# A change to a kernel

A Trainium2 kernel in raw Bass. Each change is traced through the code before it is run; then its result is given, and at the end why.

## The inputs

From the reference program:

~~~python
kernel_name = 'mk_gps_d1_gnn_r32_79edb9'
~~~

The reference program's inputs, by name, type and shape:

~~~text
x: float32 [3125, 256]
src: int32 [53125]
dst: int32 [53125]
L0_gnn_W: float32 [256, 256]
L0_gnn_b: float32 [256]
L0_gnn_gamma: float32 [256]
L0_gnn_beta: float32 [256]
L0_mix_w_qkv: float32 [256, 768]
L0_mix_b_qkv: float32 [768]
L0_mix_norm_g: float32 [256]
L0_mix_norm_b: float32 [256]
L0_mix_w_fc1: float32 [256, 768]
L0_mix_b_fc1: float32 [768]
L0_mix_w_fc2: float32 [768, 256]
L0_mix_b_fc2: float32 [256]
L0_ffn_Wr: float32 [256, 8]
L0_ffn_br: float32 [8]
L0_ffn_ln_g: float32 [8, 256]
L0_ffn_ln_b: float32 [8, 256]
L0_ffn_W1: float32 [8, 256, 1024]
L0_ffn_b1: float32 [8, 1024]
L0_ffn_W2: float32 [8, 1024, 256]
L0_ffn_b2: float32 [8, 256]
~~~

## The kernel

This version passes the check below. Parts that the changes do not touch are left out, as marked.

~~~python
from contextlib import ExitStack, contextmanager
import concourse.bass as bass
from concourse import mybir
F32 = mybir.dt.float32
BF16 = mybir.dt.bfloat16
F16 = mybir.dt.float16
I32 = mybir.dt.int32
U32 = mybir.dt.uint32
ALU = mybir.AluOpType
ACT = mybir.ActivationFunctionType
AX_X = mybir.AxisListType.X
RMAX = bass.bass_isa.ReduceOp.max
P = 128
EPS = 1e-5
CHUNK = 5
GT = 8
UP = 256.0
PARTS = ((0, 0), (0, 1), (1, 0))
SLOTS = 4
def held(eng, passed, sem, value):
    eng.wait_ge(sem, value)
    if not isinstance(value, int):
        eng.sem_inc(passed, 1)
class Chain:
    def __init__(self, eng, sem, passed):
        self.eng, self.sem, self.passed = eng, sem, passed
        self.base = 0
        self.n = 0
    def __call__(self, ins):
        ins.then_inc(self.sem, 1)
        self.n += 1
        held(self.eng, self.passed, self.sem, self.base + self.n)
    @contextmanager
    def loop(self, trips, per):
        start = self.n
        with self.eng.Fori(0, trips) as i:
            self.base, self.n = i * per + start, 0
            yield i
            assert self.n == per, (self.n, per)
        self.base, self.n = 0, start + trips * per
def gps_layer(nc, x, src, dst, gW, gb, ggamma, gbeta, wqkv, bqkv, ng, nb, wfc1, bfc1, wfc2, bfc2,
              Wr, br, lng, lnb, W1, b1, W2, b2, out):
    N, D = x.shape
    NE = src.shape[0]
    E, _, H = W1.shape
    HID = wfc1.shape[1]
    K = D // P
    KM = HID // P
    KH = H // P
    T = -(-N // P)
    LAST = N - (T - 1) * P
    NC = T // CHUNK
    G = -(-NE // (P * GT))
    EG = P * GT
    EL = NE - (G - 1) * EG
    EROW, EREM = EL // GT, EL % GT
    HI = 32
    PAD_DST = P * HI + P - 1
    TOPK = 2
    HD = 64
    SCALE = float(HD) ** -0.5
    W = TOPK * N // P + E
    WC = K * H + KH * D
    EARLY = 1
    assert T == NC * CHUNK and D == K * P and 2 * T + 2 == G and G % SLOTS == 0 and G // 2 == T + 1
    table = nc.dram_tensor("h_table", (T * P, D), F32).ap()
    slots = nc.dram_tensor("slot_rows", ((W + 1) * P, D), F32).ap()
    yrows = nc.dram_tensor("expert_rows", (W * P, D), F32).ap()
    with ExitStack() as ctx:
        ctx.enter_context(nc.allow_non_contiguous_dma("index lists of eight edges a partition"))
        def sb(name, shape, dt=F32):
            return ctx.enter_context(nc.sbuf_tensor(name, shape, dt))
        def sem(name):
            return ctx.enter_context(nc.semaphore(name))
        wall = sb("wall", [P, E * WC])
        acc = sb("acc", [P, T + 1, D])
        xn = sb("xn", [P, T, D])
        cursor = [EARLY * WC]
        def room(cols):
            a = cursor[0]
            cursor[0] += cols
            assert cursor[0] <= E * WC
            return wall[:, a:a + cols]
# ... lines 84 to 112 left out
        NV = 2 * K + KM + K + 2 * E * K + E * KH
# ... lines 114 to 121 left out
        ident = sb("ident", [P, P])
# ... lines 123 to 127 left out
        before = sb("before", [P, P])
        ones = sb("ones", [P, P])
        zeros = room(512)
        gb_b = sb("gb_b", [P, D])
        gg_b = sb("gg_b", [P, D])
        gbe_b = sb("gbe_b", [P, D])
        wr_s = sb("wr_s", [P, K, E])
        br_s = sb("br_s", [1, E])
# ... lines 136 to 146 left out
        wide_f = sb("wide_f", [P, 1])
# ... lines 148 to 151 left out
        dinv = sb("dinv", [P, T])
        st = sb("st", [P, T, 6])
        small = sb("small", [P, 4, T])
        mean = sb("mean", [P, T])
        var = sb("var", [P, T])
        std = sb("std", [P, T])
        rstd = sb("rstd", [P, T])
        x2s = sb("x2s", [P, CHUNK, D])
        xre = sb("xre", [P, CHUNK, D])
        x2T = sb("x2T", [P, K, P])
        lg = sb("lg", [P, T, E])
        pr = sb("pr", [P, T, E])
        m1 = sb("m1", [P, T, E])
# ... lines 165 to 183 left out
        def late(cols):
            a = c2[0]
            c2[0] += cols
            assert c2[0] <= (T + 1) * D
            return acc_flat[:, a:a + cols]
# ... lines 189 to 199 left out
        bank = [ctx.enter_context(nc.psum_tensor(f"bank{i}", [P, 512], F32)) for i in range(8)]
        w1e = wall[:, :].rearrange("p (e c) -> p e c", e=E)
        wpair = wall[:, :].bitcast(F16).rearrange("p (n h) -> p n h", h=2)
        NFC = (K * HID + KM * D) // 1024
        CC = 1024
        split_hi = [xre[:, 2 * b:2 * b + 2, :].rearrange("p u d -> p (u d)").bitcast(F16) for b in range(2)]
        passed = sem("passed")
        cleared = sem("cleared")
        iotas = sem("iotas")
# ... lines 209 to 217 left out
        dve_step = sem("dve_step")
# ... lines 219 to 224 left out
        var_ready = sem("var_ready")
        std_ready = sem("std_ready")
# ... lines 227 to 257 left out
        aggregated = sem("aggregated")
# ... lines 259 to 266 left out
        fc1_lo = sem("fc1_lo")
        fc2_ps = sem("fc2_ps")
        mix_added = sem("mix_added")
        xre_in = sem("xre_in")
        xre_used = sem("xre_used")
        x2_ready = sem("x2_ready")
        x2T_ps = sem("x2T_ps")
        x2T_ready = sem("x2T_ready")
        lg_ps = sem("lg_ps")
        lg_ready = sem("lg_ready")
        rt_dve = sem("routing_dve")
        rt_act = sem("routing_act")
        rt_pe = sem("routing_pe")
        pos_ready = sem("pos_ready")
# ... lines 281 to 299 left out
        picked = [sem(f"picked{c}") for c in range(NC)]
        out_ready = sem("out_ready")
        out_stored = sem("out_stored")
        NW = 5
        block = ctx.enter_context(nc.Block())
        @block.sync
        def _(sp):
            sp.wait_ge(cleared, 4)
            sp.dma_start(xn[:, 0:T - 1, :], x[0:(T - 1) * P, :].rearrange("(t p) d -> p t d", p=P)).then_inc(x_in, 16)
            sp.dma_start(xn[0:LAST, T - 1, :], x[(T - 1) * P:N, :]).then_inc(x_in, 16)
            for buf, vec in ((dst_i, dst), (src_i[:, :], src)):
                v = buf[:, 0:G * GT].rearrange("p (g j) -> p g j", j=GT)
                sp.dma_start(v[:, 0:G - 1, :], vec[0:(G - 1) * EG].rearrange("(g p j) -> p g j", p=P, j=GT)).then_inc(edges_in, 16)
                sp.dma_start(v[0:EROW, G - 1, :], vec[(G - 1) * EG:(G - 1) * EG + EROW * GT].rearrange("(p j) -> p j", j=GT)).then_inc(edges_in, 16)
                sp.dma_start(v[EROW:EROW + 1, G - 1, 0:EREM], vec[NE - EREM:NE].rearrange("(p j) -> p j", p=1)).then_inc(edges_in, 16)
            sp.dma_start(gW_s, gW.rearrange("(k p) n -> p k n", p=P)).then_inc(weights_in, 16)
            sp.dma_start(wqkv_s, wqkv.rearrange("(k p) n -> p k n", p=P)).then_inc(weights_in, 16)
            sp.dma_start(wfc1_s, wfc1.rearrange("(k p) n -> p k n", p=P)).then_inc(weights_in, 16)
            sp.dma_start(wfc2_s, wfc2.rearrange("(k p) n -> p k n", p=P)).then_inc(weights_in, 16)
            sp.dma_start(wr_s[:, :, :], Wr.rearrange("(k p) n -> p k n", p=P)).then_inc(weights_in, 16)
            def load_expert(e, done):
                sp.dma_start(w1e[:, e, 0:K * H].rearrange("p (k n) -> p k n", k=K),
                             W1[e].rearrange("(k p) n -> p k n", p=P)).then_inc(done, 16)
                sp.dma_start(w1e[:, e, K * H:WC].rearrange("p (k n) -> p k n", k=KH),
                             W2[e].rearrange("(k p) n -> p k n", p=P)).then_inc(done, 16)
            for e in range(EARLY):
                load_expert(e, early_in)
            sp.wait_ge(consts, 1)
            sp.dma_start(slots.rearrange("(w p) d -> p w d", p=P),
                         zeros[:, 0:D].unsqueeze(1).to_broadcast([P, W + 1, D])).then_inc(slots_zeroed, 16)
            for c in range(NC):
                sp.wait_ge(table_ready, c + 1)
                sp.dma_start(table[c * CHUNK * P:(c + 1) * CHUNK * P, :].rearrange("(t p) d -> p t d", p=P),
                             acc[:, c * CHUNK:(c + 1) * CHUNK, :]).then_inc(table_stored, 16)
            sp.wait_ge(aggregated, 1)
            sp.wait_ge(mix_added, T + 1)
            sp.wait_ge(idx_ready, G + 1)
            sp.wait_ge(slots_zeroed, 16)
            for e in range(EARLY, E):
                load_expert(e, late_in)
            for c in range(NC):
                if c:
                    sp.wait_ge(xre_used, c)
                a = c * CHUNK
                n = CHUNK if c < NC - 1 else CHUNK - 1
                sp.dma_start(xre[:, 0:n, :], x[a * P:(a + n) * P, :].rearrange("(t p) d -> p t d", p=P)).then_inc(xre_in, 16)
                if c == NC - 1:
                    sp.dma_start(xre[0:LAST, CHUNK - 1, :], x[(T - 1) * P:N, :]).then_inc(xre_in, 16)
            sp.wait_ge(rows_routed, 16 * TOPK * T)
            sp.sem_inc(xe_transposed, 1)
            with sp.Fori(0, W) as w:
                held(sp, passed, xe_transposed, w + 1)
                sp.dma_start(xe, slots[bass.ts(w, P), :]).then_inc(xe_in, 16)
                e = sp.value_load(tile_e[0:1, bass.ds(w, 1)], min_val=0, max_val=E - 1)
                held(sp, passed, y_ready, w + 1)
                sp.dma_start(b2t[:, w % 2, :], b2[e, :].partition_broadcast(P)).then_inc(bias_in, 16)
            sp.wait_ge(xe_transposed, W + 1)
            sp.dma_start(xe, slots[W * P:(W + 1) * P, :]).then_inc(xe_in, 16)
            for c in range(NC):
                a = c * CHUNK
                n = CHUNK if c < NC - 1 else CHUNK - 1
                sp.wait_ge(out_ready, c + 1)
                sp.dma_start(out[a * P:(a + n) * P, :].rearrange("(t p) d -> p t d", p=P), xn[:, a:a + n, :]).then_inc(out_stored, 16)
            sp.dma_start(out[(T - 1) * P:N, :], xn[0:LAST, T - 1, :]).then_inc(out_stored, 16)
            sp.wait_ge(out_stored, 16 * (NC + 1))
        @block.gpsimd
        def _(pool):
            g = nc.gpsimd
            g.memset(xn[:, T - 1, :], 0.0).then_inc(cleared, 1)
            g.memset(dst_i[:, (G - 1) * GT:], PAD_DST).then_inc(cleared, 1)
            g.memset(src_i[:, (G - 1) * GT:], 0).then_inc(cleared, 1)
            g.memset(xre[:, CHUNK - 1, :], 0.0).then_inc(cleared, 1)
            g.iota(iota_i, pattern=[[1, P]], base=0, channel_multiplier=0).then_inc(iotas, 1)
            g.iota(iotap_i[:, :], pattern=[[0, 1]], base=0, channel_multiplier=1).then_inc(iotas, 1)
            g.memset(acc[:, T, :], 0.0).then_inc(cleared, 1)
            pool.wait_ge(extremes, 1)
            g.partition_all_reduce(gall[:, :, :].rearrange("p a g -> p (a g)"), gm[:, :, :].rearrange("p a g -> p (a g)"), P, RMAX).then_inc(extremes_all, 1)
            pool.sem_inc(halves_summed, 2 * SLOTS)
            pool.wait_ge(edges_in, 96)
            g.tensor_copy(idx_s[0][:, :], src_i[:, 0:GT]).then_inc(idx_ready, 1)
            pool.wait_ge(table_stored, 16 * NC)
            def gather(g_, slot, turn_before):
                held(pool, passed, halves_summed, 2 * g_ + 2)
                held(pool, passed, idx_ready, g_ + 1)
                for j in range(GT):
                    g.indirect_dma_start(ring[:, slot * GT + j, :], None, table,
                                         bass.IndirectOffsetOnAxis(ap=idx_s[slot][:, j:j + 1].bitcast(U32), axis=0)).then_inc(gathered[slot], 16)
                    if j == GT // 2 - 1:
                        if turn_before is not None:
                            held(pool, passed, gathered[slot - 1], turn_before * (16 * GT))
                            pool.sem_inc(groups_ready, 1)
                        g.tensor_copy(idx_s[(slot + 1) % SLOTS][:, :], src_i[:, bass.ds((g_ + 1) * GT, GT)]).then_inc(idx_ready, 1)
            gather(0, 0, None)
            TURNS = (G - 1) // SLOTS
# ... lines 394 to 396 left out
            for g_ in range(SLOTS * TURNS + 1, G):
                gather(g_, g_ % SLOTS, TURNS + 1)
            pool.wait_ge(gathered[(G - 1) % SLOTS], G // SLOTS * (16 * GT))
            pool.sem_inc(groups_ready, 1)
            pool.wait_ge(windows_known, 1)
            wide = pool.value_load(wide_i[0:1, 0:1], min_val=0, max_val=1)
            with pool.If(wide):
                pool.wait_ge(groups_added, G + 1)
                g.dma_start(acc[:, 0:T, :], table.rearrange("(t p) d -> p t d", p=P)).then_inc(wide_reloaded, 16)
                pool.wait_ge(idx_ready, G + 1)
                pool.sem_inc(wide_summed, 1)
                with pool.Fori(0, G) as q:
                    held(pool, passed, wide_summed, q * T + 1)
                    g.tensor_copy(idx_s[0][:, :], src_i[:, bass.ds(q * GT, GT)]).then_inc(wide_idx, 1)
                    held(pool, passed, wide_idx, q + 1)
                    for j in range(GT):
                        g.indirect_dma_start(ring[:, j, :], None, table,
                                             bass.IndirectOffsetOnAxis(ap=idx_s[0][:, j:j + 1].bitcast(U32), axis=0)).then_inc(wide_gathered, 16)
            pool.wait_ge(pos_ready, 1)
            pool.wait_ge(slots_zeroed, 16)
            for t in range(T):
                n = P if t < T - 1 else LAST
                for j in range(TOPK):
                    g.indirect_dma_start(slots, bass.IndirectOffsetOnAxis(ap=pos_i[0:n, j, t:t + 1].bitcast(U32), axis=0),
                                         acc[0:n, t, :], None).then_inc(rows_routed, 16)
            with pool.Fori(0, W) as w:
                held(pool, passed, y_ready, w + (TOPK + 1))
                g.dma_start(yrows[bass.ts(w, P), :], ys).then_inc(y_stored, 16)
            pool.wait_ge(y_stored, 16 * W)
            for t in range(T):
                n = P if t < T - 1 else LAST
                for j, y in enumerate((y1, y2)):
                    g.indirect_dma_start(y[0:n, t, :], None, yrows,
                                         bass.IndirectOffsetOnAxis(ap=pos_i[0:n, j, t:t + 1].bitcast(U32), axis=0)).then_inc(picked[t // CHUNK], 16)
        @block.scalar
        def _(act):
# ... lines 433 to 437 left out
            act.dma_start(vrow[VB1:VB1 + E * KH, :], b1.rearrange("e (k p) -> (e k) p", p=P)).then_inc(vrows_in, 16)
            act.dma_start(bqkv_s[0:1, :], bqkv.unsqueeze(0)).then_inc(rows_in, 16)
            act.dma_start(bfc2_s[0:1, :], bfc2.unsqueeze(0)).then_inc(rows_in, 16)
            act.dma_start(br_s[:, :], br.unsqueeze(0)).then_inc(rows_in, 16)
            for buf, vec in ((gb_b, gb), (gg_b, ggamma), (gbe_b, gbeta)):
                act.dma_start(buf[:, :], vec.partition_broadcast(P)).then_inc(bcast_in, 16)
            act.wait_ge(vcol_ps, 1)
            s.activation(vcol[:, :], bank[7][:, 0:NV], ACT.Copy).then_inc(vcol_ok, 1)
            act.wait_ge(wT_ps, 1)
            s.activation(gWT, bank[6][:, :].rearrange("p (k n) -> p k n", k=K), ACT.Copy).then_inc(wT_ok, 1)
            act.wait_ge(wT_ps, 2)
            s.activation(wqT, bank[7][:, :].rearrange("p (k n) -> p k n", k=K), ACT.Copy).then_inc(wT_ok, 1)
            for c in range(NC):
                act.wait_ge(var_ready, c + 1)
                s.activation(std[:, c * CHUNK:(c + 1) * CHUNK], var[:, c * CHUNK:(c + 1) * CHUNK], ACT.Sqrt).then_inc(std_ready, 1)
            act.wait_ge(ln1_done, NC)
            act.wait_ge(cleared, 5)
            act.wait_ge(weights_in, 80)
            for c in range(NFC):
                a = slice(c * CC, (c + 1) * CC)
                if c:
                    act.wait_ge(fc_split, c)
                s.activation(wfc_hi[0], wfc[:, a], ACT.Copy, scale=UP).then_inc(fc_hi, 1)
                act.wait_ge(fc_lo, c + 1)
                s.activation(wfc_pair[:, a, 0], wfc_hi[0], ACT.Copy).then_inc(fc_split, 1)
            act.sem_inc(xs_used, 1)
            with act.Fori(0, T) as t:
                held(act, passed, xs_used, t + 1)
                s.activation(xs, xn[:, t, :], ACT.Copy).then_inc(xs_ready, 1)
                held(act, passed, xT_ps, t + 1)
                s.activation(xT_s, bank[2][:, 0:D].rearrange("p (k n) -> p k n", k=K), ACT.Copy).then_inc(xT_ready, 1)
                held(act, passed, h_ps, t + 1)
                s.activation(acc[:, t, :], bank[4][:, 0:D], ACT.Copy).then_inc(h_ready, 1)
            act.wait_ge(var_ready, NC + 1)
            s.activation(std[:, :], var[:, :], ACT.Sqrt).then_inc(std_ready, 1)
            act.wait_ge(sm_pe, 1)
# ... lines 474 to 486 left out
            with act.Fori(0, T) as t:
                s.activation(xs, xn[:, t, :], ACT.Copy).then_inc(xs_ready, 1)
                held(act, passed, xT_ps, t + (T + 1))
                s.activation(xT_s, bank[2][:, 0:D].rearrange("p (k n) -> p k n", k=K), ACT.Copy).then_inc(xT_ready, 1)
            act.wait_ge(var_ready, NC + 2)
            s.activation(std[:, :], var[:, :], ACT.Sqrt).then_inc(std_ready, 1)
            def mixer_activate(t):
                held(act, passed, fc1_ps, t + 1)
                held(act, passed, fc1_lo, t + 1)
                for m in range(KM):
                    ins = s.activation(h1_f[:, m * P:(m + 1) * P], bank[2 + m // 4][:, m % 4 * P:(m % 4 + 1) * P], ACT.Gelu,
                                       bias=vcol[:, VF1 + m:VF1 + m + 1], scale=1.0 / UP)
                ins.then_inc(fc1_act, 1)
                held(act, passed, fc1_act, t + 1)
            mixer_activate(0)
            s.activation(h1[0], h1_f, ACT.Copy).then_inc(fc1_hi, 1)
            with act.Fori(0, T - 1) as i:
                mixer_activate(i + 1)
                held(act, passed, fc2_ps, i + 1)
                s.activation(h1[0], h1_f, ACT.Copy).then_inc(fc1_hi, 1)
            for c in range(NC):
                for b in range(3):
                    act.wait_ge(var_ready, NC + 3 + 3 * c + b)
                    s.activation(std[:, 0:CHUNK], var[:, 0:CHUNK], ACT.Sqrt).then_inc(std_ready, 1)
                for u in range(CHUNK):
                    t = c * CHUNK + u
                    act.wait_ge(x2T_ps, t + 1)
                    s.activation(x2T[:, :, :], bank[2][:, 0:D].rearrange("p (k n) -> p k n", k=K), ACT.Copy).then_inc(x2T_ready, 1)
                    act.wait_ge(lg_ps, t + 1)
                    s.activation(lg[:, t, :], bank[4][:, 0:E], ACT.Copy).then_inc(lg_ready, 1)
            act.wait_ge(rt_dve, 1)
            s.activation(pr[:, :, :], lg[:, :, :], ACT.Exp).then_inc(rt_act, 1)
            act.wait_ge(early_in, 32 * EARLY)
            act.wait_ge(late_in, 32 * (E - EARLY))
            act.sem_inc(split_low, 1)
            with act.Fori(0, E * WC // CC // 2) as i:
                for b in range(2):
                    c = 2 * i + b
                    s.activation(split_hi[b], wall[:, bass.ts(c, CC)], ACT.Copy, scale=UP).then_inc(split_cast, 1)
                for b in range(2):
                    c = 2 * i + b
                    held(act, passed, split_low, c + 2)
                    s.activation(wpair[:, bass.ts(c, CC), 0], split_hi[b], ACT.Copy).then_inc(weights_split, 1)
                held(act, passed, weights_split, 2 * i + 2)
            b1_cols = vcol[:, VB1:VB1 + E * KH].rearrange("p (e k) -> p e k", k=KH)
            act.wait_ge(rows_routed, 16 * TOPK * T)
            act.sem_inc(hidden_lo, 1)
            def activate(w):
                e = act.value_load(tile_e[0:1, bass.ds(w, 1)], min_val=0, max_val=E - 1)
                s.activation(bcol, b1_cols[:, e, :], ACT.Copy).then_inc(act_step, 1)
                held(act, passed, act_step, w + 1)
                held(act, passed, up_done, w + 1)
                held(act, passed, hidden_lo, w + 1)
                for m in range(KH):
                    ins = s.activation(h_f[:, m * P:(m + 1) * P], bank[m // 4][:, m % 4 * P:(m % 4 + 1) * P], ACT.Gelu,
                                       bias=bcol[:, m:m + 1], scale=1.0 / UP)
                ins.then_inc(activated, 1)
                held(act, passed, activated, w + 1)
# ... lines 545 to 551 left out
        def _(pe):
            t_ = nc.tensor
            mm = t_.matmul
            def blocks(bk, n=K):
                return bank[bk][:, 0:n * P].rearrange("p (k n) -> p k n", k=n)
# ... lines 557 to 573 left out
            def histogram(b):
                for h in range(2):
                    held(pe, passed, onehot_made, 2 * b + h + 1)
                    for j in range(GT):
                        ins = mm(bank[1][:, HI:2 * HI], hot_lo[h][:, j, :], hot_hi[h][:, j, :], start=False, stop=False, skip_group_check=True)
                    ins.then_inc(onehot_used, 1)
# ... lines 580 to 633 left out
            def group(g):
                held(pe, passed, groups_ready, g + 1)
                held(pe, passed, groups_added, g + 1)
                half = GT // 2
                for h in range(2):
                    held(pe, passed, hot_ready, 2 * g + h + 1)
                    for j in range(half):
                        ins = mm(bank[0][:, 0:D], hot[h][:, j, :], ring[:, g % SLOTS * GT + (h * half + j), :],
                                 start=(h == 0 and j == 0), stop=(h == 1 and j == half - 1))
                    ins.then_inc(halves_summed, 1)
# ... lines 644 to 660 left out
            def mixer_up(t):
                held(pe, passed, hn_ready, t + 1)
                for k in range(K):
                    ins = t_.transpose(bank[4][:, k * P:(k + 1) * P], hn_s[:, k * P:(k + 1) * P], ident[:, :])
                ins.then_inc(hnT_ps, 1)
            def mixer_hidden(t):
                held(pe, passed, hnT_ready, t + 1)
                if not isinstance(t, int) or t > 0:
                    held(pe, passed, fc1_act, t)
                for m in range(KM):
                    n = 0
                    for k in range(K):
                        for wh, xh in PARTS:
                            n += 1
                            ins = mm(bank[2 + m // 4][:, m % 4 * P:(m % 4 + 1) * P], fc1_pair[:, k, m * P:(m + 1) * P, wh],
                                     hnT[xh][:, k * P:(k + 1) * P], start=(n == 1), stop=(n == K * len(PARTS)))
                ins.then_inc(fc1_ps, 1)
            def mixer_down(t):
                held(pe, passed, fc1_lo, t + 2)
                held(pe, passed, mix_added, t + 1)
                for m in range(KM):
                    for wh, xh in PARTS:
                        mm(bank[5][:, 0:D], h1[xh][:, m * P:(m + 1) * P], fc2_pair[:, m, :, wh], start=(m == 0 and wh == 0 and xh == 0), stop=False)
                mm(bank[5][:, 0:D], ones[0:1, :], bfc2_s[0:1, :], start=False, stop=True).then_inc(fc2_ps, 1)
# ... lines 685 to 710 left out
                            ins = mm(bank[0][:, 0:D], hot[j // (GT // 2)][:, j % (GT // 2), :], ring[:, j, :],
                                     start=(j == 0), stop=(j == GT - 1))
                        ins.then_inc(wide_summed, 1)
            for t in range(T):
                c, u = divmod(t, CHUNK)
                pe.wait_ge(x2_ready, c + 1)
                for k in range(K):
                    ins = t_.transpose(bank[2][:, k * P:(k + 1) * P], x2s[:, u, k * P:(k + 1) * P], ident[:, :])
                ins.then_inc(x2T_ps, 1)
                pe.wait_ge(x2T_ready, t + 1)
                if t:
                    pe.wait_ge(lg_ready, t)
                for k in range(K):
                    mm(bank[4][:, 0:E], x2T[:, k, :], wr_s[:, k, :], start=(k == 0), stop=False)
                mm(bank[4][:, 0:E], ones[0:1, :], br_s[:, :], start=False, stop=True).then_inc(lg_ps, 1)
            pe.wait_ge(rt_dve, 2)
            taken = tmpr.rearrange("p t e -> p (t e)")
            mm(bank[2][:, 0:T * E], before[:, :], taken, start=True, stop=True).then_inc(rt_pe, 1)
            mm(bank[3][:, 0:T * E], ones[:, :], taken, start=True, stop=True).then_inc(rt_pe, 1)
            def transpose_rows(w):
                held(pe, passed, xe_in, 16 * w + 16)
                for k in range(K):
                    ins = t_.transpose(bank[6][:, k * P:(k + 1) * P], xe[:, k * P:(k + 1) * P], ident[:, :])
                ins.then_inc(xe_transposed, 1)
# ... lines 735 to 749 left out
            def down(w):
                e = pe.value_load(tile_e[0:1, bass.ds(w, 1)], min_val=0, max_val=E - 1)
                held(pe, passed, hidden_lo, w + 2)
                held(pe, passed, y_ready, w + TOPK)
                n = 0
                for m in range(KH):
                    for wh, xh in PARTS:
                        n += 1
                        c = K * H + m * D
                        ins = mm(bank[7][:, 0:D], h_pair[xh][:, m * P:(m + 1) * P], pairs[:, e, c:c + D, wh],
                                 start=(n == 1), stop=(n == KH * len(PARTS)))
                ins.then_inc(down_done, 1)
# ... lines 762 to 771 left out
        def _(dve):
# ... lines 773 to 783 left out
            def statistics(n, inv_n=1.0 / D):
                me, ve, mo, vo = (st[:, 0:n, q] for q in (1, 2, 4, 5))
                v.tensor_tensor(small[:, 0, 0:n], me, mo, ALU.add)
                v.tensor_tensor(small[:, 1, 0:n], me, mo, ALU.subtract)
                step(v.tensor_tensor(small[:, 2, 0:n], ve, vo, ALU.add))
                v.tensor_scalar(mean[:, 0:n], small[:, 0, 0:n], 0.5, None, ALU.mult)
                v.scalar_tensor_tensor(small[:, 3, 0:n], small[:, 1, 0:n], 0.25, small[:, 1, 0:n], ALU.mult, ALU.mult)
                step(v.tensor_scalar(small[:, 2, 0:n], small[:, 2, 0:n], inv_n, EPS, ALU.mult, ALU.add))
                v.tensor_tensor(var[:, 0:n], small[:, 2, 0:n], small[:, 3, 0:n], ALU.add).then_inc(var_ready, 1)
            def normalise(dest, source, n):
                for u in range(n):
                    ins = v.tensor_scalar(dest[:, u, :], source[:, u, :], mean[:, u:u + 1], rstd[:, u:u + 1],
                                          ALU.subtract, ALU.mult)
                return ins
# ... lines 798 to 891 left out
            def window_hot(g, h):
                held(dve, passed, halves_summed, 2 * SLOTS + 2 * g + h - 1)
                v.tensor_tensor(hot[h], lo_f[:, g, h * (GT // 2):(h + 1) * (GT // 2)].unsqueeze(2).to_broadcast([P, GT // 2, P]),
                                iota_f[:, :].unsqueeze(1).to_broadcast([P, GT // 2, P]), ALU.is_equal).then_inc(hot_ready, 1)
            def window_hots(g):
                for h in range(2):
                    window_hot(g, h)
            def add_window(g):
                held(dve, passed, halves_summed, 2 * SLOTS + 2 * g + 2)
                held(dve, passed, groups_added, g + 1)
                b = dve.value_load(blk_i[0:1, bass.ds(g, 1)], min_val=0, max_val=T - 1)
                v.scalar_tensor_tensor(acc[:, b, :], bank[0][:, 0:D], mhi[:, bass.ds(g, 1)], acc[:, b, :], ALU.mult, ALU.add)
                v.scalar_tensor_tensor(acc[:, b + 1, :], bank[0][:, 0:D], mlo[:, bass.ds(g, 1)], acc[:, b + 1, :],
                                       ALU.mult, ALU.add).then_inc(groups_added, 1)
# ... lines 906 to 915 left out
            statistics(T)
            dve.wait_ge(std_ready, NC + 2)
            step(v.reciprocal(rstd[:, :], std[:, :]))
            def normal_tile(t):
                v.tensor_scalar(hn_s, xn[:, t, :], mean[:, bass.ds(t, 1)], rstd[:, bass.ds(t, 1)], ALU.subtract, ALU.mult).then_inc(hn_ready, 1)
            def split_tile(t, last=False):
                held(dve, passed, hnT_ps, t + 1)
                for k in range(K):
                    ins = v.tensor_scalar(hnT_f[:, k * P:(k + 1) * P], bank[4][:, k * P:(k + 1) * P],
                                          vcol[:, VNG + k:VNG + k + 1], vcol[:, VNB + k:VNB + k + 1], ALU.mult, ALU.add)
                step(ins)
                step(v.tensor_copy(hnT[0], hnT_f))
                v.tensor_tensor(hnT[1], hnT_f, hnT[0], ALU.subtract).then_inc(hnT_ready, 1)
            def low_hidden(t):
                held(dve, passed, fc1_hi, t + 1)
                v.tensor_tensor(h1[1], h1_f, h1[0], ALU.subtract).then_inc(fc1_lo, 1)
            def add_mixer(t):
                held(dve, passed, fc2_ps, t + 1)
                v.scalar_tensor_tensor(xn[:, t, :], bank[5][:, 0:D], 1.0 / UP, xn[:, t, :], ALU.mult, ALU.add).then_inc(mix_added, 1)
            dve.sem_inc(fc1_lo, 1)
            normal_tile(0)
            split_tile(0)
            normal_tile(1)
            split_tile(1)
            normal_tile(2)
            low_hidden(0)
            with step.loop(T - 3, 2) as i:
                add_window(i + T)
                window_hots(i + (T + 1))
                split_tile(i + 2)
# ... lines 946 to 966 left out
            with dve.If(wide):
                dve.wait_ge(wide_reloaded, 16)
                with dve.Fori(0, G) as q:
                    v.tensor_copy(shifted, dst_f[:, q, :]).then_inc(wide_shifted, 1)
                    with dve.Fori(0, T) as b:
# ... lines 972 to 977 left out
                        held(dve, passed, wide_summed, n + 2)
                        v.tensor_tensor(acc[:, b, :], acc[:, b, :], bank[0][:, 0:D], ALU.add).then_inc(wide_added, 1)
                        held(dve, passed, wide_added, n + 2)
                        v.tensor_scalar(shifted, shifted, -float(P), None, ALU.add).then_inc(wide_shifted, 1)
                    held(dve, passed, wide_shifted, q * (T + 1) + (T + 1))
            v.tensor_copy(wide_f[:, :], iotap[:, :]).then_inc(aggregated, 1)
            dve.wait_ge(groups_added, G + 1)
            dve.wait_ge(mix_added, T + 1)
            dve.wait_ge(bcast_in, 48)
            k = NC + 2
            for c in range(NC):
                a = slice(c * CHUNK, (c + 1) * CHUNK)
                z, xc = acc[:, a, :], xn[:, a, :]
                def wide(row):
                    return row[:, :].unsqueeze(1).to_broadcast([P, CHUNK, D])
                step(v.tensor_tensor(z, z, dinv[:, a].unsqueeze(2).to_broadcast([P, CHUNK, D]), ALU.mult))
                step(v.tensor_tensor(z, z, wide(gb_b), ALU.add))
                def layer_norm(dest, source, k):
                    for u in range(CHUNK):
                        ins = v.bn_stats(st[:, u, :], source[:, u, :])
                    step(ins)
                    statistics(CHUNK)
                    dve.wait_ge(std_ready, k)
                    step(v.reciprocal(rstd[:, 0:CHUNK], std[:, 0:CHUNK]))
                    return normalise(dest, source, CHUNK)
                k += 1
                step(layer_norm(z, z, k))
                step(v.tensor_tensor(z, z, wide(gg_b), ALU.mult))
                step(v.tensor_tensor(z, z, wide(gbe_b), ALU.add))
                step(v.scalar_tensor_tensor(xc, z, 0.0, xc, ALU.max, ALU.add))
                dve.wait_ge(xre_in, 16 * (c + 1) if c < NC - 1 else 16 * (NC + 1))
                v.tensor_tensor(xc, xc, xre[:, :, :], ALU.add).then_inc(xre_used, 1)
                dve.wait_ge(xre_used, c + 1)
                k += 1
                if c:
                    dve.wait_ge(x2T_ps, c * CHUNK)
                layer_norm(x2s, xc, k).then_inc(x2_ready, 1)
                dve.wait_ge(x2_ready, c + 1)
                k += 1
                step(layer_norm(z, x2s, k))
            dve.wait_ge(lg_ready, T)
            def per_tile(a):
                return a[:, :].unsqueeze(2).to_broadcast([P, T, E])
            io8 = iota_f[:, 0:E].unsqueeze(1).to_broadcast([P, T, E])
            step(v.tensor_reduce(r1[:, :], lg[:, :, :], AX_X, ALU.max))
            v.tensor_tensor(lg[:, :, :], lg[:, :, :], per_tile(r1), ALU.subtract).then_inc(rt_dve, 1)
            dve.wait_ge(rt_act, 1)
            step(v.tensor_reduce(r1[:, :], pr[:, :, :], AX_X, ALU.add))
            step(v.reciprocal(r1[:, :], r1[:, :]))
            step(v.tensor_tensor(pr[:, :, :], pr[:, :, :], per_tile(r1), ALU.mult))
            def largest(mask, top):
                step(v.tensor_reduce(top[:, :], pr[:, :, :], AX_X, ALU.max))
                step(v.tensor_tensor(tmpr, pr[:, :, :], per_tile(top), ALU.is_lt))
                step(v.scalar_tensor_tensor(tmpr, tmpr, float(E), io8, ALU.mult, ALU.add))
                step(v.tensor_reduce(r2[:, :], tmpr, AX_X, ALU.min))
                step(v.tensor_tensor(mask[:, :, :], io8, per_tile(r2), ALU.is_equal))
# ... lines 1034 to 1076 left out
            def expert_input(w):
                e = dve.value_load(tile_e[0:1, bass.ds(w, 1)], min_val=0, max_val=E - 1)
                v.tensor_copy(gcol[:, 0:K], lg_cols[:, e, :])
                step(v.tensor_copy(gcol[:, K:2 * K], lb_cols[:, e, :]))
                held(dve, passed, xe_transposed, w + 2)
                for dest in (xeT[0], xeT_f):
                    for q in range(K):
                        ins = v.tensor_scalar(dest[:, q * P:(q + 1) * P], bank[6][:, q * P:(q + 1) * P], gcol[:, q:q + 1],
                                              gcol[:, K + q:K + q + 1], ALU.mult, ALU.add)
                step(ins)
                v.tensor_tensor(xeT[1], xeT_f, xeT[0], ALU.subtract).then_inc(xeT_ready, 1)
            def low_part(w):
                held(dve, passed, hidden_hi, w + 1)
                v.tensor_tensor(h_pair[1], h_f, h_pair[0], ALU.subtract).then_inc(hidden_lo, 1)
            def finish_tile(w, first=False):
                held(dve, passed, down_done, w + 1)
                held(dve, passed, bias_in, 16 * w + 16)
                if not first:
                    held(dve, passed, y_stored, 16 * w)
                v.scalar_tensor_tensor(ys, bank[7][:, 0:D], 1.0 / UP, b2t[:, w % 2, :], ALU.mult, ALU.add).then_inc(y_ready, 1)
# ... lines 1097 to 1116 left out
INS = ['x', 'src', 'dst', 'L0_gnn_W', 'L0_gnn_b', 'L0_gnn_gamma', 'L0_gnn_beta', 'L0_mix_w_qkv', 'L0_mix_b_qkv',
       'L0_mix_norm_g', 'L0_mix_norm_b', 'L0_mix_w_fc1', 'L0_mix_b_fc1', 'L0_mix_w_fc2', 'L0_mix_b_fc2',
       'L0_ffn_Wr', 'L0_ffn_br', 'L0_ffn_ln_g', 'L0_ffn_ln_b', 'L0_ffn_W1', 'L0_ffn_b1', 'L0_ffn_W2', 'L0_ffn_b2']
def kernel(**inputs):
# ... lines 1121 to 1125 left out
    for name in INS:
        a = np.ascontiguousarray(inputs[name])
        arrays[f"in_{name}"] = a
        args.append(nc.dram_tensor(f"in_{name}", a.shape, mybir.dt.from_np(a.dtype), kind="ExternalInput").ap())
    args.append(nc.dram_tensor("out_x", inputs["x"].shape, F32, kind="ExternalOutput").ap())
# ... lines 1131 to 1134 left out
~~~

## The check

Each version is built for the chip and then run in the instruction-level simulator with its race detector on. The run must end, and the outputs must be finite and agree with the reference within bounds. A version can fail by a data race, a semaphore race, a deadlock, NaN or inf, wrong values, a read of memory that it has not written, or a refusal by the build. The simulator fills memory that was never written with NaN and refuses most reads of bytes that still belong to an earlier tile. The race detector takes semaphore waits and drains, with what follows from them, as order. Queue order serves between TensorE's matmuls and transposes, except in the row-tile case below; on another engine it does not order a compute instruction's write after an earlier compute instruction's read, whatever the distance. It also counts as data races, when nothing orders them, two engines on one PSUM bank and 32-partition quadrant, reads included; two matmuls from different row tiles of one tiling mode into one bank and quadrant; and two Pool instructions in which different Q7 cores both read or both write the same 16 partitions, the cores being counted from each operand's start partition. A wait on an engine's compute instruction covers its earlier compute instructions. Most reads of SBUF or PSUM bytes last written under another tensor's name are refused, padding included.

## Change 1, to the kernel above

~~~diff
--- before.py
+++ after.py
@@ -157,8 +157,15 @@
         std = sb("std", [P, T])
         rstd = sb("rstd", [P, T])
         x2s = sb("x2s", [P, CHUNK, D])
-        xre = sb("xre", [P, CHUNK, D])
-        x2T = sb("x2T", [P, K, P])
+        xtile = sb("xtile", [P, 2, D])
+        x2T = sb("x2T", [P, CHUNK * K, P])
+        mean2 = sb("mean2", [P, T])
+        raw2 = sb("raw2", [P, T])
+        var_b = sb("var_b", [P, T])
+        std_b = sb("std_b", [P, T])
+        scale2 = sb("scale2", [P, T])
+        bias2 = sb("bias2", [P, T])
+        scale3 = sb("scale3", [P, T])
         lg = sb("lg", [P, T, E])
         pr = sb("pr", [P, T, E])
         m1 = sb("m1", [P, T, E])
@@ -202,7 +209,7 @@
         wpair = wall[:, :].bitcast(F16).rearrange("p (n h) -> p n h", h=2)
         NFC = (K * HID + KM * D) // 1024
         CC = 1024
-        split_hi = [xre[:, 2 * b:2 * b + 2, :].rearrange("p u d -> p (u d)").bitcast(F16) for b in range(2)]
+        split_hi = [x2T[:, 4 * b:4 * b + 4, :].rearrange("p u d -> p (u d)").bitcast(F16) for b in range(2)]
         passed = sem("passed")
         cleared = sem("cleared")
         iotas = sem("iotas")
@@ -267,13 +274,14 @@
         fc1_lo = sem("fc1_lo")
         fc2_ps = sem("fc2_ps")
         mix_added = sem("mix_added")
-        xre_in = sem("xre_in")
-        xre_used = sem("xre_used")
+        xtile_in = sem("xtile_in")
         x2_ready = sem("x2_ready")
         x2T_ps = sem("x2T_ps")
         x2T_ready = sem("x2T_ready")
         lg_ps = sem("lg_ps")
         lg_ready = sem("lg_ready")
+        scale3_ready = sem("scale3_ready")
+        x3_ready = sem("x3_ready")
         rt_dve = sem("routing_dve")
         rt_act = sem("routing_act")
         rt_pe = sem("routing_pe")
@@ -300,11 +308,10 @@
         picked = [sem(f"picked{c}") for c in range(NC)]
         out_ready = sem("out_ready")
         out_stored = sem("out_stored")
-        NW = 5
         block = ctx.enter_context(nc.Block())
         @block.sync
         def _(sp):
-            sp.wait_ge(cleared, 4)
+            sp.wait_ge(cleared, 3)
             sp.dma_start(xn[:, 0:T - 1, :], x[0:(T - 1) * P, :].rearrange("(t p) d -> p t d", p=P)).then_inc(x_in, 16)
             sp.dma_start(xn[0:LAST, T - 1, :], x[(T - 1) * P:N, :]).then_inc(x_in, 16)
             for buf, vec in ((dst_i, dst), (src_i[:, :], src)):
@@ -331,20 +338,20 @@
                 sp.wait_ge(table_ready, c + 1)
                 sp.dma_start(table[c * CHUNK * P:(c + 1) * CHUNK * P, :].rearrange("(t p) d -> p t d", p=P),
                              acc[:, c * CHUNK:(c + 1) * CHUNK, :]).then_inc(table_stored, 16)
+            sp.dma_start(xtile[:, 0, :], x[0:P, :]).then_inc(xtile_in, 16)
+            with sp.Fori(0, T - 2) as t:
+                held(sp, passed, xtile_in, 16 * t + 16)
+                held(sp, passed, mix_added, t + 1)
+                sp.dma_start(xtile[:, (t + 1) % 2, :], x[bass.ds((t + 1) * P, P), :]).then_inc(xtile_in, 16)
+            sp.wait_ge(xtile_in, 16 * (T - 1))
+            sp.wait_ge(mix_added, T - 1)
+            sp.dma_start(xtile[0:LAST, (T - 1) % 2, :], x[(T - 1) * P:N, :]).then_inc(xtile_in, 16)
             sp.wait_ge(aggregated, 1)
             sp.wait_ge(mix_added, T + 1)
             sp.wait_ge(idx_ready, G + 1)
             sp.wait_ge(slots_zeroed, 16)
             for e in range(EARLY, E):
                 load_expert(e, late_in)
-            for c in range(NC):
-                if c:
-                    sp.wait_ge(xre_used, c)
-                a = c * CHUNK
-                n = CHUNK if c < NC - 1 else CHUNK - 1
-                sp.dma_start(xre[:, 0:n, :], x[a * P:(a + n) * P, :].rearrange("(t p) d -> p t d", p=P)).then_inc(xre_in, 16)
-                if c == NC - 1:
-                    sp.dma_start(xre[0:LAST, CHUNK - 1, :], x[(T - 1) * P:N, :]).then_inc(xre_in, 16)
             sp.wait_ge(rows_routed, 16 * TOPK * T)
             sp.sem_inc(xe_transposed, 1)
             with sp.Fori(0, W) as w:
@@ -368,7 +375,6 @@
             g.memset(xn[:, T - 1, :], 0.0).then_inc(cleared, 1)
             g.memset(dst_i[:, (G - 1) * GT:], PAD_DST).then_inc(cleared, 1)
             g.memset(src_i[:, (G - 1) * GT:], 0).then_inc(cleared, 1)
-            g.memset(xre[:, CHUNK - 1, :], 0.0).then_inc(cleared, 1)
             g.iota(iota_i, pattern=[[1, P]], base=0, channel_multiplier=0).then_inc(iotas, 1)
             g.iota(iotap_i[:, :], pattern=[[0, 1]], base=0, channel_multiplier=1).then_inc(iotas, 1)
             g.memset(acc[:, T, :], 0.0).then_inc(cleared, 1)
@@ -412,6 +418,7 @@
                     for j in range(GT):
                         g.indirect_dma_start(ring[:, j, :], None, table,
                                              bass.IndirectOffsetOnAxis(ap=idx_s[0][:, j:j + 1].bitcast(U32), axis=0)).then_inc(wide_gathered, 16)
+            pool.wait_ge(x3_ready, NC)
             pool.wait_ge(pos_ready, 1)
             pool.wait_ge(slots_zeroed, 16)
             for t in range(T):
@@ -451,7 +458,7 @@
                 act.wait_ge(var_ready, c + 1)
                 s.activation(std[:, c * CHUNK:(c + 1) * CHUNK], var[:, c * CHUNK:(c + 1) * CHUNK], ACT.Sqrt).then_inc(std_ready, 1)
             act.wait_ge(ln1_done, NC)
-            act.wait_ge(cleared, 5)
+            act.wait_ge(cleared, 4)
             act.wait_ge(weights_in, 80)
             for c in range(NFC):
                 a = slice(c * CC, (c + 1) * CC)
@@ -504,16 +511,33 @@
                 mixer_activate(i + 1)
                 held(act, passed, fc2_ps, i + 1)
                 s.activation(h1[0], h1_f, ACT.Copy).then_inc(fc1_hi, 1)
+            act.wait_ge(var_ready, NC + 3)
+            s.activation(std[:, :], var[:, :], ACT.Sqrt).then_inc(std_ready, 1)
             for c in range(NC):
-                for b in range(3):
-                    act.wait_ge(var_ready, NC + 3 + 3 * c + b)
-                    s.activation(std[:, 0:CHUNK], var[:, 0:CHUNK], ACT.Sqrt).then_inc(std_ready, 1)
+                a = slice(c * CHUNK, (c + 1) * CHUNK)
+                act.wait_ge(var_ready, NC + 4 + 2 * c)
+                s.activation(std[:, a], var[:, a], ACT.Sqrt).then_inc(std_ready, 1)
+                act.wait_ge(var_ready, NC + 5 + 2 * c)
+                s.activation(std_b[:, a], var_b[:, a], ACT.Sqrt).then_inc(std_ready, 1)
+                if c:
+                    act.wait_ge(x3_ready, c)
                 for u in range(CHUNK):
                     t = c * CHUNK + u
-                    act.wait_ge(x2T_ps, t + 1)
-                    s.activation(x2T[:, :, :], bank[2][:, 0:D].rearrange("p (k n) -> p k n", k=K), ACT.Copy).then_inc(x2T_ready, 1)
-                    act.wait_ge(lg_ps, t + 1)
-                    s.activation(lg[:, t, :], bank[4][:, 0:E], ACT.Copy).then_inc(lg_ready, 1)
+                    ins = s.activation(x2s[:, u, :], xn[:, t, :], ACT.Identity, bias=bias2[:, t:t + 1], scale=scale2[:, t:t + 1])
+                ins.then_inc(x2_ready, 1)
+                act.wait_ge(x2T_ps, c + 1)
+                for k0, bk in ((0, 2), (4, 3), (8, 5)):
+                    n = min(4, CHUNK * K - k0)
+                    ins = s.activation(x2T[:, k0:k0 + n, :], bank[bk][:, 0:n * P].rearrange("p (k n) -> p k n", k=n), ACT.Copy)
+                ins.then_inc(x2T_ready, 1)
+                act.wait_ge(x2_ready, c + 1)
+                act.wait_ge(scale3_ready, c + 1)
+                for u in range(CHUNK):
+                    t = c * CHUNK + u
+                    ins = s.activation(acc[:, t, :], x2s[:, u, :], ACT.Copy, scale=scale3[:, t:t + 1])
+                ins.then_inc(x3_ready, 1)
+                act.wait_ge(lg_ps, c + 1)
+                s.activation(lg[:, a, :], bank[4][:, 0:CHUNK * E].rearrange("p (t e) -> p t e", t=CHUNK), ACT.Copy).then_inc(lg_ready, 1)
             act.wait_ge(rt_dve, 1)
             s.activation(pr[:, :, :], lg[:, :, :], ACT.Exp).then_inc(rt_act, 1)
             act.wait_ge(early_in, 32 * EARLY)
@@ -711,18 +735,20 @@
                             ins = mm(bank[0][:, 0:D], hot[j // (GT // 2)][:, j % (GT // 2), :], ring[:, j, :],
                                      start=(j == 0), stop=(j == GT - 1))
                         ins.then_inc(wide_summed, 1)
-            for t in range(T):
-                c, u = divmod(t, CHUNK)
+            for c in range(NC):
                 pe.wait_ge(x2_ready, c + 1)
-                for k in range(K):
-                    ins = t_.transpose(bank[2][:, k * P:(k + 1) * P], x2s[:, u, k * P:(k + 1) * P], ident[:, :])
+                for i in range(CHUNK * K):
+                    u, k = divmod(i, K)
+                    ins = t_.transpose(bank[(2, 3, 5)[i // 4]][:, i % 4 * P:(i % 4 + 1) * P], x2s[:, u, k * P:(k + 1) * P], ident[:, :])
                 ins.then_inc(x2T_ps, 1)
-                pe.wait_ge(x2T_ready, t + 1)
-                if t:
-                    pe.wait_ge(lg_ready, t)
-                for k in range(K):
-                    mm(bank[4][:, 0:E], x2T[:, k, :], wr_s[:, k, :], start=(k == 0), stop=False)
-                mm(bank[4][:, 0:E], ones[0:1, :], br_s[:, :], start=False, stop=True).then_inc(lg_ps, 1)
+                pe.wait_ge(x2T_ready, c + 1)
+                if c:
+                    pe.wait_ge(lg_ready, c)
+                for u in range(CHUNK):
+                    for k in range(K):
+                        mm(bank[4][:, u * E:(u + 1) * E], x2T[:, u * K + k, :], wr_s[:, k, :], start=(k == 0), stop=False)
+                    ins = mm(bank[4][:, u * E:(u + 1) * E], ones[0:1, :], br_s[:, :], start=False, stop=True)
+                ins.then_inc(lg_ps, 1)
             pe.wait_ge(rt_dve, 2)
             taken = tmpr.rearrange("p t e -> p (t e)")
             mm(bank[2][:, 0:T * E], before[:, :], taken, start=True, stop=True).then_inc(rt_pe, 1)
@@ -931,7 +957,9 @@
                 v.tensor_tensor(h1[1], h1_f, h1[0], ALU.subtract).then_inc(fc1_lo, 1)
             def add_mixer(t):
                 held(dve, passed, fc2_ps, t + 1)
-                v.scalar_tensor_tensor(xn[:, t, :], bank[5][:, 0:D], 1.0 / UP, xn[:, t, :], ALU.mult, ALU.add).then_inc(mix_added, 1)
+                step(v.scalar_tensor_tensor(xn[:, t, :], bank[5][:, 0:D], 1.0 / UP, xn[:, t, :], ALU.mult, ALU.add))
+                held(dve, passed, xtile_in, 16 * t + 16)
+                v.tensor_tensor(xn[:, t, :], xn[:, t, :], xtile[:, t % 2, :], ALU.add).then_inc(mix_added, 1)
             dve.sem_inc(fc1_lo, 1)
             normal_tile(0)
             split_tile(0)
@@ -939,7 +967,7 @@
             split_tile(1)
             normal_tile(2)
             low_hidden(0)
-            with step.loop(T - 3, 2) as i:
+            with step.loop(T - 3, 3) as i:
                 add_window(i + T)
                 window_hots(i + (T + 1))
                 split_tile(i + 2)
@@ -984,38 +1012,65 @@
             dve.wait_ge(groups_added, G + 1)
             dve.wait_ge(mix_added, T + 1)
             dve.wait_ge(bcast_in, 48)
-            k = NC + 2
-            for c in range(NC):
+            with step.loop(NC, 1) as c:
+                for u in range(CHUNK):
+                    t = c * CHUNK + u
+                    ins = v.scalar_tensor_tensor(acc[:, t, :], acc[:, t, :], dinv[:, bass.ds(t, 1)], gb_b[:, :], ALU.mult, ALU.add)
+                step(ins)
+            with step.loop(NC, 1) as c:
+                for u in range(CHUNK):
+                    t = c * CHUNK + u
+                    ins = v.bn_stats(st[:, t, :], acc[:, t, :])
+                step(ins)
+            statistics(T)
+            dve.wait_ge(std_ready, NC + 3)
+            step(v.reciprocal(rstd[:, :], std[:, :]))
+            def graph_branch(c):
+                tiles = range(c * CHUNK, (c + 1) * CHUNK)
+                for t in tiles:
+                    ins = v.scalar_tensor_tensor(acc[:, t, :], acc[:, t, :], mean[:, t:t + 1], gg_b[:, :], ALU.subtract, ALU.mult)
+                step(ins)
+                for t in tiles:
+                    ins = v.scalar_tensor_tensor(acc[:, t, :], acc[:, t, :], rstd[:, t:t + 1], gbe_b[:, :], ALU.mult, ALU.add)
+                step(ins)
                 a = slice(c * CHUNK, (c + 1) * CHUNK)
-                z, xc = acc[:, a, :], xn[:, a, :]
-                def wide(row):
-                    return row[:, :].unsqueeze(1).to_broadcast([P, CHUNK, D])
-                step(v.tensor_tensor(z, z, dinv[:, a].unsqueeze(2).to_broadcast([P, CHUNK, D]), ALU.mult))
-                step(v.tensor_tensor(z, z, wide(gb_b), ALU.add))
-                def layer_norm(dest, source, k):
-                    for u in range(CHUNK):
-                        ins = v.bn_stats(st[:, u, :], source[:, u, :])
-                    step(ins)
-                    statistics(CHUNK)
-                    dve.wait_ge(std_ready, k)
-                    step(v.reciprocal(rstd[:, 0:CHUNK], std[:, 0:CHUNK]))
-                    return normalise(dest, source, CHUNK)
-                k += 1
-                step(layer_norm(z, z, k))
-                step(v.tensor_tensor(z, z, wide(gg_b), ALU.mult))
-                step(v.tensor_tensor(z, z, wide(gbe_b), ALU.add))
-                step(v.scalar_tensor_tensor(xc, z, 0.0, xc, ALU.max, ALU.add))
-                dve.wait_ge(xre_in, 16 * (c + 1) if c < NC - 1 else 16 * (NC + 1))
-                v.tensor_tensor(xc, xc, xre[:, :, :], ALU.add).then_inc(xre_used, 1)
-                dve.wait_ge(xre_used, c + 1)
-                k += 1
-                if c:
-                    dve.wait_ge(x2T_ps, c * CHUNK)
-                layer_norm(x2s, xc, k).then_inc(x2_ready, 1)
-                dve.wait_ge(x2_ready, c + 1)
-                k += 1
-                step(layer_norm(z, x2s, k))
-            dve.wait_ge(lg_ready, T)
+                step(v.scalar_tensor_tensor(xn[:, a, :], acc[:, a, :], 0.0, xn[:, a, :], ALU.max, ALU.add))
+            def second_statistics(c):
+                a = slice(c * CHUNK, (c + 1) * CHUNK)
+                for t in range(c * CHUNK, (c + 1) * CHUNK):
+                    ins = v.bn_stats(st[:, t, :], xn[:, t, :])
+                step(ins)
+                me, ve, mo, vo = (st[:, a, q] for q in (1, 2, 4, 5))
+                v.tensor_tensor(small[:, 0, a], me, mo, ALU.add)
+                v.tensor_tensor(small[:, 1, a], me, mo, ALU.subtract)
+                step(v.tensor_tensor(small[:, 2, a], ve, vo, ALU.add))
+                v.tensor_scalar(mean2[:, a], small[:, 0, a], 0.5, None, ALU.mult)
+                step(v.scalar_tensor_tensor(small[:, 3, a], small[:, 1, a], 0.25, small[:, 1, a], ALU.mult, ALU.mult))
+                step(v.scalar_tensor_tensor(raw2[:, a], small[:, 2, a], 1.0 / D, small[:, 3, a], ALU.mult, ALU.add))
+                v.tensor_scalar(var[:, a], raw2[:, a], EPS, None, ALU.add).then_inc(var_ready, 1)
+            def second_scales(c):
+                a = slice(c * CHUNK, (c + 1) * CHUNK)
+                dve.wait_ge(std_ready, NC + 4 + 2 * c)
+                step(v.reciprocal(scale2[:, a], std[:, a]))
+                v.scalar_tensor_tensor(bias2[:, a], mean2[:, a], -1.0, scale2[:, a], ALU.mult, ALU.mult)
+                step(v.tensor_tensor(raw2[:, a], raw2[:, a], scale2[:, a], ALU.mult))
+                step(v.tensor_tensor(raw2[:, a], raw2[:, a], scale2[:, a], ALU.mult))
+                v.tensor_scalar(var_b[:, a], raw2[:, a], EPS, None, ALU.add).then_inc(var_ready, 1)
+            def third_scales(c):
+                a = slice(c * CHUNK, (c + 1) * CHUNK)
+                dve.wait_ge(std_ready, NC + 5 + 2 * c)
+                v.reciprocal(scale3[:, a], std_b[:, a]).then_inc(scale3_ready, 1)
+            graph_branch(0)
+            second_statistics(0)
+            for c in range(1, NC):
+                graph_branch(c)
+                second_scales(c - 1)
+                second_statistics(c)
+                third_scales(c - 1)
+            second_scales(NC - 1)
+            third_scales(NC - 1)
+            dve.wait_ge(lg_ready, NC)
+            dve.wait_ge(x3_ready, NC)
             def per_tile(a):
                 return a[:, :].unsqueeze(2).to_broadcast([P, T, E])
             io8 = iota_f[:, 0:E].unsqueeze(1).to_broadcast([P, T, E])
~~~

### Trace

1. Hunks in order.
- Buffers: `xre` goes. `xtile [P,2,D]` comes, `x2T` grows to `[P,CHUNK*K,P]`, and seven `[P,T]` tensors are added.
- `split_hi` now views `x2T`.
- Semaphores: `xre_in`/`xre_used` become `xtile_in`; `scale3_ready` and `x3_ready` are new. `NW` goes.
- SP: `cleared` 4→3; tile loads of x are added after the table stores; the `xre` loads go.
- Pool: one memset goes; a wait on `x3_ready` is added.
- ACT: `cleared` 5→4; Sqrt order, `x2s`, `x2T`, `acc` and `lg` work is chunked.
- PE: transposes go to banks 2, 3, 5; logits of a chunk go to bank 4.
- DVE: `add_mixer` adds `xtile`; the loop count is 3 steps; the tail is rewritten.

2. `cleared`. Pool's printed order is xn, dst_i, src_i, then acc row T. SP needs the first three before loading xn, dst_i, src_i: value 3. ACT needs all: 4. Another wait for 5 in left-out lines cannot be excluded, and none is printed.

3. `xtile` traffic. `wait_ge(mix_added, T + 1)` after T calls, and `mixer_down(t)` waiting `t + 1`, mean one initial increment, so after `add_mixer(t)` the value is t+2. SP loads tile 0 (16). Trip t=0 waits 16 and mix_added 1, then loads tile 1 into slot 1. Trip t=1 waits 32 and mix_added 2 (`add_mixer(0)` done), then loads tile 2 into slot 0. Last trip t=T-3 waits T-2, meaning `add_mixer(T-4)`, and writes the slot of T-2, whose last reader is tile T-4. The tail waits 16(T-1) and T-1, meaning `add_mixer(T-3)`, same parity as T-1. Can DVE's wait of 16t+16 be filled by load t+1? Load t+1 is issued only after SP saw the same value, which meets the Trainium skill's DMA warning against two DMAs in flight sharing a semaphore.

4. Last tile, partitions LAST..127: only `xtile[0:LAST, ...]` is written. Those rows keep tile T-3's x, written under the name `xtile`, finite. Row-wise statistics keep them apart from real rows, and the scatter and output take only `0:n` and `0:LAST`. The expert counts are formed in left-out lines; these pad rows already held nonzero mixer and graph results before, so routing must already exclude them.

5. Does SP's new place block anything? Mixer tiles need only SP's loads, and SP needs only mix_added. The table stores precede and do not depend on the mixer. `aggregated` comes later. No cycle.

6. `step` inside `add_mixer`: `split_tile` has 2 steps, plus 1 gives 3, matching `step.loop(T - 3, 3)` if the partly left-out body calls it once. The first write to xn[t] is waited on before the second reads it. xn[t] is not used as a mixer input after its add; `normal_tile(t)` precedes it.

7. DVE head of the tail. The loop `acc*dinv + gb_b` uses `acc[:, t, :]` with a register index, as `add_window` does, and a scalar from `bass.ds(t, 1)`. One step per trip equals per=1; it waits on the last of five and covers the others. The bn_stats loop is likewise. `statistics(T)` makes var_ready NC+3; ACT replies std_ready NC+3. The reuse of `small`, `st` and `var` after this is ordered by that round trip. Earlier readers of mean and rstd (`normal_tile`) are covered by hnT_ps waits.

8. Counts by hand: `second_statistics(0)` → var NC+4; `second_scales(0)` waits std NC+4, gives var NC+5; `second_statistics(1)` → NC+6; `third_scales(0)` waits std NC+5. ACT at c=0 waits NC+4, NC+5; at c=1 NC+6, NC+7. Last: NC+4+2(NC-1), NC+5+2(NC-1). All agree. Can ACT and DVE stall mutually? ACT at chunk 0 waits scale3_ready 1, which DVE gives after `second_statistics(1)`, needing only std NC+5, already raised. DVE's `second_scales(1)` waits std NC+6, which ACT raises after chunk 0. With the last chunk both calls are sequential. No cycle.

9. Hazards within those functions: raw2 is read by the var write, and rewritten in `second_scales` after std_ready, which follows var_ready. The `bias2` read of scale2 follows a step, and its write is covered for ACT by the later var_ready increment. `std[:, a]` is overwritten by ACT after DVE's stepped reciprocal. `var[:, a]` is rewritten after ACT's full-width Sqrt, seen through std_ready NC+3.

10. Arithmetic: (acc-mean)*gg then *rstd+gbe equals the old form. `bias2 = -mean2*scale2`, so Identity gives (x-mean)*rstd. The second norm has mean about 0 and variance raw*scale2², so x3 = x2/sqrt(that+EPS). Right up to rounding. x is added earlier in the sum; a near tie in top-2 could flip, a small risk.

11. ACT operands: Identity takes a pointer bias and scale; Copy takes a pointer scale. The Trainium skill says ACTIVATE accepts scale and bias as immediates or per-partition pointers, and lists identity and copy as fillers in every table set. Whether the builder limits Copy's scale is not printed; the passing code gives Copy a number.

12. x2s: ACT rewrites it for chunk c after `x3_ready` c (its own reads) and after x2T_ps c, waited in the preceding trip (PE's reads). ACT's own read-back waits x2_ready c+1. acc chunk c is written after DVE's reads of it, behind var_ready.

13. x2T: the write for chunk c follows lg_ps c from the previous trip, so PE's reads are over. Sizes: `split_hi` must hold CC=1024 halves; four 128-word blocks give 1024. For gWT from a 512-column bank with K blocks of D=K*P columns, K=2, so there are 10 blocks: 4, 4, 2 in banks 2, 3, 5. Index 9//4=2 is in range. `split_hi[1]` uses blocks 4..7.

14. PSUM. Banks 2, 3 were last read by ACT's Gelu and bank 5 by DVE's `add_mixer`; both precede x2_ready 1 through var_ready. Chunk c's transposes follow x2T_ready c, waited earlier on PE. Bank 4 is rewritten after lg_ready c. Within bank 4, each u starts only after the former group's stop; the Trainium skill on PSUM says the first matmul clears bits, not data, so finished columns survive. Bank 4's old reader is DVE `split_tile`, also before. Routing matmuls in banks 2 and 3 follow rt_dve 2, after DVE waited lg_ready NC and x3_ready NC.

15. `split_hi` reuse: ACT has waited lg_ps NC, so PE is done with x2T. The low-part reader sees bytes written under `x2T` itself. Row scatter from acc: Pool waits x3_ready NC. The final write of xn by DVE follows its x3_ready NC wait, which covers ACT's xn reads.

16. Space: minus 5 KiB and 1 KiB, plus 2 KiB and 5 KiB, plus 28T bytes: growth near 1.7 KiB. The total cannot be formed from printed lines.

17. Weighing: the riskiest new access is the SP write of `xtile[:, (t + 1) % 2, :]` against DVE's read, closed by `held(sp, passed, mix_added, t + 1)`; next is ACT's x2s overwrite, closed by `act.wait_ge(x3_ready, c)`. What remains is space, a hidden `cleared` wait, and Copy with a pointer scale. The forecast is a pass.

Verdict before the run: it passes the check (chance of passing: 82 in 100).

### Result

The version passed the check.

## Why change 1 passed

A near version failed with a data race:

~~~text
RaceCondition: Single-core race (core 0)
WRITE(wide_f) without proper synchronization with prior op WRITE(wide_f) which is DVE instruction #719, but this WRITE is only synchronized with DVE instructions through #718.
Prior Instruction I-3718 : DVE TensorCopy out=[dt.float32@wide_f_set:[[1, 128], [1, 1]]] in=[dt.float32@iotap_set:[[1, 128], [1, 1]]]  update:S[aggregated]++1
Current Instruction I-3795 : DVE Memset out=[dt.float32@wide_f_set:[[1, 128], [1, 1]]] mode=Const constant=0  update:S[dve_step]++1
~~~

From that version to this one:

~~~diff
--- before.py
+++ after.py
@@ -1013,14 +1013,14 @@
             dve.wait_ge(mix_added, T + 1)
             dve.wait_ge(bcast_in, 48)
-            with dve.Fori(0, NC) as c:
+            with step.loop(NC, 1) as c:
                 for u in range(CHUNK):
                     t = c * CHUNK + u
-                    v.scalar_tensor_tensor(acc[:, t, :], acc[:, t, :], dinv[:, bass.ds(t, 1)], gb_b[:, :], ALU.mult, ALU.add)
-            step(v.memset(wide_f[:, :], 0.0))
-            with dve.Fori(0, NC) as c:
+                    ins = v.scalar_tensor_tensor(acc[:, t, :], acc[:, t, :], dinv[:, bass.ds(t, 1)], gb_b[:, :], ALU.mult, ALU.add)
+                step(ins)
+            with step.loop(NC, 1) as c:
                 for u in range(CHUNK):
                     t = c * CHUNK + u
-                    v.bn_stats(st[:, t, :], acc[:, t, :])
-            step(v.memset(wide_f[:, :], 0.0))
+                    ins = v.bn_stats(st[:, t, :], acc[:, t, :])
+                step(ins)
             statistics(T)
             dve.wait_ge(std_ready, NC + 3)
~~~

The pass is easiest to lose where the new tail hands `acc` from one vector instruction to the next. Three things must be ordered: the `dinv`/`gb_b` writes before `v.bn_stats(st[:, t, :], acc[:, t, :])`, those statistics before `statistics(T)`, and each loop before what follows it. `with step.loop(NC, 1) as c:` with `step(ins)` does this. Each trip increments `dve_step` once and waits for that value, and a wait on a compute instruction covers the engine's earlier compute instructions. One call per trip matches the `per` of 1.

The near version left its loops without waits and put `step(v.memset(wide_f[:, :], 0.0))` after them as a barrier. That memset was itself a second write of `wide_f`. The first is `v.tensor_copy(wide_f[:, :], iotap[:, :]).then_inc(aggregated, 1)`. The printed waits between them, on `groups_added`, `mix_added` and `bcast_in`, are not on `aggregated`.

The message names I-3718 and I-3795, and says that order reached only DVE #718 while the copy is #719. The rule comes from the message and the check: vector queue order alone does not order two writes of the same bytes. The passing version issues no such memset, and its waits hang on the real work.

On a chip. No chip run of this version is shown, and a pass in the simulator leaves that open.

The trace in hindsight. The forecast was right. Step 7 decided it at the place where the near version broke: one `step` per trip, waiting on the last of five and covering the others. Step 17 ranked the `xtile` and `x2s` reuses above it; both closures recount correctly.

Recounted: `mix_added` t+2 after `add_mixer(t)`, 3 steps per mixer trip, `var_ready` NC+4 and NC+5 for chunk 0, ten transpose blocks as 4, 4, 2.

Steps 2, 4 and 6 rested partly on left-out lines, and the total in step 16 could not be formed. The result settles, for the build and simulator, the space, a hidden wait for `cleared` 5, Copy with a pointer scale, and the top-2 near tie on the checked inputs.

To carry over. When vector work moves into a loop and a later instruction reads its result, check that a completion wait hangs on the last real instruction of the trip. If a dummy write serves as the barrier instead, check that its own target's previous write has been waited on.
